# A change to a kernel

A Trainium2 kernel in raw Bass. Each change is traced through the code before it is run; then its result is given, and at the end why.

## The inputs

The reference program's inputs, by name, type and shape:

~~~text
L0_attn_x: float32 [4, 512, 128]
L0_attn_ln_g: float32 [128]
L0_attn_ln_b: float32 [128]
L0_attn_mh_g: float32 [8, 64]
L0_attn_mh_b: float32 [8, 64]
L0_attn_W_up_l: float32 [256, 128]
L0_attn_b_up_l: float32 [256]
L0_attn_W_up_r: float32 [512, 128]
L0_attn_b_up_r: float32 [512]
L0_attn_W_down: float32 [128, 512]
L0_attn_b_down: float32 [128]
L0_attn_conv_w: float32 [4]
L0_attn_conv_b: float32 []
L0_attn_W_skip: float32 [512, 256]
L0_attn_b_skip: float32 [512]
L0_attn_W_i: float32 [8, 256]
L0_attn_b_i: float32 [8]
L0_attn_W_f: float32 [8, 256]
L0_attn_b_f: float32 [8]
L0_attn_W_o: float32 [512, 256]
L0_attn_b_o: float32 [512]
L0_attn_W_q: float32 [512, 256]
L0_attn_b_q: float32 [512]
L0_attn_W_k: float32 [512, 256]
L0_attn_b_k: float32 [512]
L0_attn_W_v: float32 [512, 256]
L0_attn_b_v: float32 [512]
L0_ffn_w_router: float32 [128, 8]
L0_ffn_w1: float32 [8, 128, 512]
L0_ffn_b1: float32 [8, 512]
L0_ffn_w2: float32 [8, 512, 128]
L0_ffn_b2: float32 [8, 128]
~~~

## The kernel

This version passes the check below. Parts that the changes do not touch are left out, as marked.

~~~python
from contextlib import ExitStack
import concourse.bass as bass
from concourse import mybir
F32 = mybir.dt.float32
BF16 = mybir.dt.bfloat16
I32 = mybir.dt.int32
U32 = mybir.dt.uint32
ALU = mybir.AluOpType
ACT = mybir.ActivationFunctionType
AX_X = mybir.AxisListType.X
P = 128
D = 128
NT = 16
NB = 4
NC = 4
S = NC * P
NE = 8
F = 512
# ... lines 19 to 23 left out
H = 8
HD = 64
HID = H * HD
NP_ = H // 2
CAP = 15.0
NEG = -1.0e30
CONST = {}
# ... lines 31 to 37 left out
NCOL = 21
ROW = {"bv": 0, "bo": 512, "br": 1024, "bsk": 1536, "mhb": 2048, "mhg": 2560, "bdown": 3072, "cw": 3200, "cb": 3204}
NROW = 3205
class Steps:
    def __init__(self, eng, sem):
        self.eng, self.sem, self.base, self.n = eng, sem, 0, 0
    def did(self, ins):
        ins.then_inc(self.sem, 1)
        self.n += 1
    def do(self, ins):
        self.did(ins)
        self.eng.wait_ge(self.sem, self.base + self.n)
    def settle(self):
        self.eng.wait_ge(self.sem, self.base + self.n)
    def loop(self, i, per):
        self.before = self.base + self.n
# ... lines 54 to 57 left out
def macaron(nc, x, consts, colpack, rowpack, w_router, w1, w2, b2, wul, wult, wurt, wqt, wkt, wskt, wvt, wot,
# ... lines 59 to 63 left out
    with ExitStack() as ctx:
        def sb(name, shape, dt=F32):
            return ctx.enter_context(nc.sbuf_tensor(name, shape, dt))
        def sem(name):
            return ctx.enter_context(nc.semaphore(name))
        bank = [ctx.enter_context(nc.psum_tensor(f"bank{i}", [P, 512], F32)) for i in range(8)]
# ... lines 70 to 72 left out
        ROWS = sb("ROWS", [P, NROW])
# ... lines 74 to 80 left out
        WURT = sb("WURT", [P, HID])
        WQT = sb("WQT", [P, 2, HID])
        WKT = sb("WKT", [P, 2, HID])
        WSKT = sb("WSKT", [P, 2, HID])
        WVT = sb("WVT", [P, 2, HID])
        WOT = sb("WOT", [P, 2, HID])
        WVF = sb("WVF", [P, HID])
        WOF = sb("WOF", [P, HID])
        WIFT = sb("WIFT", [P, 2, 40])
        WDT = sb("WDT", [P, FC, D])
        HBX = sb("HBX", [P, 2])
        BSH = sb("BSH", [P, 2, 4])
        IDB = sb("IDB", [P, P], BF16)
        MASKB = sb("MASKB", [P, 512], BF16)
        BULB = sb("BULB", [P, 2, P])
        BIAS3 = sb("BIAS3", [65, 4 * HID], BF16)
        BMID = sb("BMID", [1, 4 * HID], BF16)
        ONES3 = sb("ONES3", [65, P], BF16)
        SEL3 = sb("SEL3", [72, H * P], BF16)
        def const(name):
            a, w = CONST[name]
            return K[:, a:a + w]
        def row(name, w):
            return ROWS[:, ROW[name]:ROW[name] + w]
        def col(name, i=0, lo=0, hi=P):
            return COLS[lo:hi, COL[name] + i:COL[name] + i + 1]
        ident = const("ident")
# ... lines 108 to 129 left out
        HT = sb("HT", [P, 2, FC, P])
        YB = sb("YB", [P, RING, D])
        QKT = sb("QKT", [P, 8, 512])
        QT, KT = QKT[:, 0:4, :], QKT[:, 4:8, :]
# ... lines 134 to 137 left out
        SA = sb("SA", [P, 4, 6])
        LA = sb("LA", [P, 12, 4])
        XT = sb("XT", [P, 512])
        YH = XNT[:, 0:2, :]
        TH = XNT[:, 2:4, :]
        XC = sb("XC", [P, 2, 512])
        TIF = sb("TIF", [40, 512])
        F15 = sb("F15", [H, 512])
        FS = sb("FS", [H, 512])
        GT = sb("GT", [96, 512])
        MM = sb("MM", [H, 512])
        MMID = sb("MMID", [H, 512], BF16)
        M3 = sb("M3", [72, 512], BF16)
        MIN = sb("MIN", [H, NC + 1])
# ... lines 152 to 161 stand in the diff
        GR = xn_flat[:, 2 * HID:4 * HID].rearrange("p (i n) -> p i n", i=2)
        SK = HT[:, :, :, :].rearrange("p i c t -> p i (c t)")
        DT = WVT[:, :, :].rearrange("p i (m t) -> p i m t", t=P)
        PT = WOT[:, :, :].rearrange("p i (m t) -> p i m t", t=P)
        w1r_flat = W1R[:, :, :].rearrange("p i n -> p (i n)")
# ... lines 167 to 178 stand in the diff
        fill_made, slots_filled, out_stored = sem("fill_made"), sem("slots_filled"), sem("out_stored")
        dve_step, pool_step = sem("dve_step"), sem("pool_step")
        def per_ffn(name):
            return [sem(f"{name}_{f}") for f in range(2)]
        def per_ffn_ring(name, n=RING):
            return [[sem(f"{name}_{f}_{i}") for i in range(n)] for f in range(2)]
# ... lines 185 to 194 left out
        folds_ready, fold_full, fold_copied = sem("folds_ready"), sem("fold_full"), sem("fold_copied")
        attn_consts = sem("attn_consts")
        a_var, a_rstd, z_ready, u_ready = sem("a_var"), sem("a_rstd"), sem("z_ready"), sem("u_ready")
        a_var2, a_rstd2, ubd_ready = sem("a_var2"), sem("a_rstd2"), sem("ubd_ready")
        pj_full, pj_free = sem("pj_full"), [sem(f"pj_free_{i}") for i in range(2)]
        tr_full, tr_free = sem("tr_full"), sem("tr_free")
# ... lines 201 to 207 stand in the diff
        TR, DM = bank[2], bank[3]
# ... lines 209 to 226 stand in the diff
            return tr_full, tr_at(b, use)
        block = ctx.enter_context(nc.Block())
        def over_blocks(eng, turn):
            for j in range(RING):
                turn(j, j, 0, True)
            with eng.Fori(1, NBLK // RING) as n:
# ... lines 233 to 278 left out
        def _(pool):
            g = nc.gpsimd
            step = Steps(pool, pool_step)
# ... lines 282 to 302 left out
            def norms(b):
                pool.wait_ge(a_var, b + 1)
                g.tensor_tensor(LA[:, 5, :], LA[:, 4, :], MHALF[:, 0:4], ALU.pow).then_inc(a_rstd, 1)
                pool.wait_ge(a_var2, b + 1)
                g.tensor_tensor(LA[:, 8, :], LA[:, 7, :], MHALF[:, 0:4], ALU.pow).then_inc(a_rstd2, 1)
                pool.wait_ge(z_ready, b + 1)
                g.tensor_tensor(UB[:, :, :], UB[:, :, :],
                                row("bdown", D).unsqueeze(1).to_broadcast([P, 4, D]), ALU.add).then_inc(ubd_ready, 1)
# ... lines 311 to 337 left out
        def _(act):
# ... lines 339 to 343 left out
            def ffn(f):
# ... lines 345 to 349 left out
                if f == 0:
                    for i, dst in enumerate((WVF, WOF)):
                        act.wait_ge(fold_full, 2 * i + 1)
                        a.activation(dst[:, :], bank[4 + 2 * i][:, :], ACT.Copy).then_inc(fold_copied, 1)
                def x_block(k, j):
                    act.wait_ge(xbt_full[f], k + 1)
                    a.activation(XBT[:, j % 2, :], bank[j % 2][:, 0:P], ACT.Copy).then_inc(xbt_copied[f], 1)
                def relu(k, j):
                    act.wait_ge(h_full[f], 2 * k + 1)
                    for c in range(2):
                        ins = a.activation(HT[:, j % 2, c, :], bank[2 + j % 2][:, c * P:(c + 1) * P], ACT.Relu,
                                           bias=W1R[:, j % 2, F + c:F + c + 1])
# ... lines 362 to 371 left out
            def head_in(b):
                act.wait_ge(pj_full, b * NPJ + 1)
                a.activation(XT[:, :], PJ[0][:, :], ACT.Identity, scale=col("g"), bias=col("b")).then_inc(pj_free[0], 1)
            def head_silu(b):
                act.wait_ge(xc_ready, b + 1)
                for j in range(2):
                    act.wait_ge(pj_full, b * NPJ + 2 + j)
                    a.activation(YH[:, j, :], PJ[(1 + j) % 2][:, :], ACT.Identity, scale=0.5,
                                 bias=HBX[:, j:j + 1]).then_inc(pj_free[(1 + j) % 2], 1)
                act.wait_ge(*pj_read_at(b, 1))
                act.wait_ge(*pj_read_at(b, 2))
                a.activation(TH, YH, ACT.Tanh).then_inc(tanh_ready, 1)
            def head_gates(b):
                act.wait_ge(pj_full, b * NPJ + 4)
# ... lines 386 to 461 stand in the diff
            ffn(1)
        @block.tensor
        def _(pe):
            t_ = nc.tensor
            def mm(o, l, r, start=True, stop=True):
                return t_.matmul(o, l, r, start=start, stop=stop, skip_group_check=True)
            def ffn(f):
# ... lines 469 to 485 left out
                mm(bank[3][:, P:2 * P], const("ones"), oh).then_inc(ranks_full[f], 1)
# ... lines 487 to 535 left out
            def pj_wait(b, u):
                pe.wait_ge(pj_free[u % 2], b * (NPJ // 2) + u // 2 + 1)
                return PJ[u % 2]
            def tr_wait(b, use):
                pe.wait_ge(tr_free, tr_at(b, use))
                return TR
            def head_z(b):
                pe.wait_ge(z_ready, b + 1)
                dst = pj_wait(b, 0)
                for j in range(4):
                    ins = t_.transpose(dst[:, j * P:(j + 1) * P], ZB[:, j, :], ident)
                ins.then_inc(pj_full, 1)
            def head_x(b):
# ... lines 549 to 627 stand in the diff
                dst = tr_wait(b, f"o{c}")
                for m in range(4):
                    ins = t_.transpose(dst[:, m * P:(m + 1) * P], OUT[:, m * P:(m + 1) * P], ident)
                ins.then_inc(tr_full, 1)
                dst = tr_wait(b, f"d{c}")
# ... lines 633 to 662 stand in the diff
            ffn(1)
        @block.vector
        def _(dve):
            v = nc.vector
            step = Steps(dve, dve_step)
            do, did = step.do, step.did
            def bc(ap, shape):
                return ap.unsqueeze(len(ap.shape)).to_broadcast(shape)
# ... lines 671 to 679 left out
            def combine(f, q):
                dve.wait_ge(y_loaded[f][q], 16)
                for t in range(4 * q, 4 * q + 4):
                    v.scalar_tensor_tensor(out=X[:, t, :], in0=YG[:, t, :], scalar=RT[:, 3, t:t + 1],
                                           in1=X[:, t, :], op0=ALU.mult, op1=ALU.add).then_inc(ffn_done[f], 1)
                dve.wait_ge(ffn_done[f], 4 * q + 4)
            def ffn(f):
# ... lines 687 to 692 left out
                v.tensor_scalar(LNA[:, 4, :], LNA[:, 3, :], 1e-5, None, ALU.add).then_inc(var_ready[f], 1)
                dve.wait_ge(rstd_ready[f], 1)
                for t in range(NT):
                    v.tensor_scalar(XN[:, t, 0:D], X[:, t, :], LNA[:, 0, t:t + 1], LNA[:, 5, t:t + 1],
                                    ALU.subtract, ALU.mult).then_inc(xn_ready[f], 1)
# ... lines 698 to 782 left out
            def attn_setup():
# ... lines 784 to 800 left out
                                   row("cw", 4).unsqueeze(1).to_broadcast([P, 2, 4]), ALU.mult))
                do(v.tensor_reduce(HBX[:, :], BSH[:, :, :], AX_X, ALU.add))
                did(v.tensor_scalar(HBX[:, :], HBX[:, :], row("cb", 1), 0.5, ALU.add, ALU.mult))
                did(v.tensor_scalar(WKT[:, :, :], WKT[:, :, :], HD ** -0.5, None, ALU.mult))
                did(v.tensor_scalar(COLS[:, COL["bk"]:COL["bk"] + 4], COLS[:, COL["bk"]:COL["bk"] + 4],
                                    HD ** -0.5, None, ALU.mult))
# ... lines 807 to 813 stand in the diff
                    did(v.tensor_tensor(row(name, HID), bank[5 + 2 * i][:, :], row(name, HID), ALU.add))
                rows = ROWS[0:1, 0:4 * HID]
                step.settle()
                do(v.tensor_copy(BIAS3[0:1, :], rows))
                do(v.tensor_tensor(rows, rows, BIAS3[0:1, :], ALU.subtract))
                do(v.tensor_copy(BMID[:, :], rows))
                did(v.tensor_copy(BIAS3[32:33, :], BMID[:, :]))
# ... lines 821 to 827 stand in the diff
                dve.wait_ge(attn_consts, 1)
            def norms(b):
                for j in range(4):
                    did(v.bn_stats(SA[:, j, :], X[:, bass.ds(b * 4 + j, 1), :].rearrange("p a d -> p (a d)")))
                step.settle()
                moments(SA, LA, D)
                v.tensor_scalar(LA[:, 4, :], LA[:, 3, :], 1e-5, None, ALU.add).then_inc(a_var, 1)
                xs = X[:, bass.ds(b * 4, 4), :]
                did(v.tensor_tensor(UB[:, :, :], xs, bc(LA[:, 0, :], [P, 4, D]), ALU.subtract))
                dve.wait_ge(a_rstd, b + 1)
                do(v.tensor_tensor(LA[:, 6, :], LA[:, 5, :], LA[:, 5, :], ALU.mult))
                do(v.tensor_tensor(LA[:, 6, :], LA[:, 6, :], LA[:, 3, :], ALU.mult))
                v.tensor_scalar(LA[:, 7, :], LA[:, 6, :], 1e-6, None, ALU.add).then_inc(a_var2, 1)
                v.tensor_tensor(UB[:, :, :], UB[:, :, :], bc(LA[:, 5, :], [P, 4, D]), ALU.mult).then_inc(u_ready, 1)
                dve.wait_ge(u_ready, b + 1)
                dve.wait_ge(a_rstd2, b + 1)
                v.tensor_tensor(ZB[:, :, :], UB[:, :, :], bc(LA[:, 8, :], [P, 4, D]), ALU.mult).then_inc(z_ready, 1)
            def add_u(b):
                xs = X[:, bass.ds(b * 4, 4), :]
                dve.wait_ge(ubd_ready, b + 1)
                do(v.tensor_tensor(xs, xs, UB[:, :, :], ALU.add))
            def silu(b):
                dve.wait_ge(tanh_ready, b + 1)
                v.scalar_tensor_tensor(out=XC[:, :, :], in0=TH, scalar=1.0, in1=YH,
                                       op0=ALU.add, op1=ALU.mult).then_inc(xc_ready, 1)
            def reset_state():
                did(v.memset(CS[:, :, 0:HD], 0.0))
                v.memset(CS[:, :, HD:HD + 1], 1.0).then_inc(cs_ready, 1)
            def gates(b):
                dve.wait_ge(*pj_read_at(b, 3))
# ... lines 858 to 860 left out
                                          op0=ALU.mult, op1=ALU.subtract))
                for c in range(NC):
                    at = slice(c * P, (c + 1) * P)
                    do(v.tensor_tensor_scan(MM[:, at], GT[0:H, at], GT[0:H, at], MIN[:, c:c + 1], ALU.max, ALU.max))
                    if c < NC - 1:
                        last = slice((c + 1) * P - 1, (c + 1) * P)
# ... lines 867 to 928 stand in the diff
                                          op0=ALU.add, op1=ALU.mult))
                do(v.tensor_reduce(HS[:, 0, :], H2[:, :, :], AX_X, ALU.add))
                do(v.tensor_scalar(HS[:, 0, :], HS[:, 0, :], 1.0 / HD, None, ALU.mult))
                v.tensor_tensor(H2[:, :, :], H2[:, :, :], bc(HS[:, 0, :], [P, H, HD]), ALU.subtract)\
                 .then_inc(cen_ready, 1)
            def variance(b, c):
                dve.wait_ge(sq_ready, b * NC + c + 1)
                do(v.tensor_reduce(HS[:, 1, :], SQ[:, :, :], AX_X, ALU.add))
                v.tensor_scalar(HS[:, 2, :], HS[:, 1, :], 1.0 / HD, 1e-6, ALU.mult, ALU.add).then_inc(hvar_ready, 1)
            def gate(b, c):
                dve.wait_ge(hn_ready, b * NC + c + 2)
                dve.wait_ge(*pj_read_at(b, pj_use(c, "r")))
                v.tensor_tensor(OUT[:, :], H2[:, :, :].rearrange("p h d -> p (h d)"), GR[:, c % 2, :], ALU.mult)\
                 .then_inc(outg_ready, 1)
            def update_x(b, c):
# ... lines 944 to 995 stand in the diff
            step.looped(NB - 1)
            sequence(NB - 1, True)
            dve.wait_ge(*tr_read_at(NB - 1, "d3"))
            ffn(1)
def _shape_constants(np):
    k = np.zeros((P, NCONST), np.float32)
    def put(name, a):
        at, w = CONST[name]
# ... lines 1004 to 1021 left out
def kernel(**inputs):
# ... lines 1023 to 1029 left out
    cols = np.zeros((P, NCOL), np.float32)
# ... lines 1031 to 1039 left out
    rows = np.concatenate([a["b_v"], a["b_o"], a["b_up_r"], a["b_skip"], a["mh_b"].ravel(), a["mh_g"].ravel(),
# ... lines 1041 to 1061 left out
~~~

## The check

Each version is built for the chip and then run in the instruction-level simulator with its race detector on. The run must end, and the outputs must be finite and agree with the reference within bounds. A version can fail by a data race, a semaphore race, a deadlock, NaN or inf, wrong values, a read of memory that it has not written, or a refusal by the build. The simulator fills memory that was never written with NaN and refuses most reads of bytes that still belong to an earlier tile.

## Change 1, to the kernel above

~~~diff
--- before.py
+++ after.py
@@ -152,10 +152,14 @@
         G3 = sb("G3", [H, NC])
         G3M = sb("G3M", [H, NC, NP_])
         AC = sb("AC", [P, NC, H])
-        E12 = sb("E12", [P, NC, 2, H])
+        EW = sb("EW", [P, NC, H])
         DEC = sb("DEC", [P, NC, NP_])
-        KW = sb("KW", [P, H, HD])
-        VX = sb("VX", [P, H, HD + 1])
+        MINM = sb("MINM", [H, NC, NP_])
+        MINB = sb("MINB", [P, NC, NP_])
+        E1 = sb("E1", [P, NP_, P])
+        QS = sb("QS", [P, NP_, P])
+        KW = sb("KW", [P, 2, H, HD])
+        VX = sb("VX", [P, 2, H, HD + 1])
         RTH = sb("RTH", [P, HID])
         xn_flat = XN[:, :, :].rearrange("p t w -> p (t w)")
         OT = xn_flat[:, 0:2 * HID].rearrange("p (i n) -> p i n", i=2)
@@ -167,12 +171,11 @@
         H2 = w1r_flat[:, 0:HID].rearrange("p (h d) -> p h d", h=H)
         SQ = w1r_flat[:, HID:2 * HID].rearrange("p (h d) -> p h d", h=H)
         CS = sb("CS", [P, NP_, HD + 1])
-        HN = sb("HN", [P, H, HD + 1])
-        DN = sb("DN", [P, 2, H])
+        DN = sb("DN", [P, 2, 2, NP_])
         HS = sb("HS", [P, 4, H])
         OUT = sb("OUT", [P, HID])
         OUTT = sb("OUTT", [P, FC, P])
-        CREDIT = sb("CREDIT", [1, 9])
+        CREDIT = sb("CREDIT", [1, 10])
         x_loaded = [sem(f"x_loaded_{q}") for q in range(4)]
         consts_loaded, cols_loaded = sem("consts_loaded"), sem("cols_loaded")
         ffn_loaded, attn_loaded = sem("ffn_loaded"), sem("attn_loaded")
@@ -201,7 +204,7 @@
         tanh_ready, xc_ready, rows_ready = sem("tanh_ready"), sem("xc_ready"), sem("rows_ready")
         rth_ready, m3_ready = sem("rth_ready"), sem("m3_ready")
         dm_full, decay_ready, st_full, pt_ready = sem("dm_full"), sem("decay_ready"), sem("st_full"), sem("pt_ready")
-        hv_full, hv_read, cs_ready = sem("hv_full"), sem("hv_read"), sem("cs_ready")
+        hv_full, hv_read, cs_ready, qs_ready = sem("hv_full"), sem("hv_read"), sem("cs_ready"), sem("qs_ready")
         cen_ready, sq_ready, hvar_ready = sem("cen_ready"), sem("sq_ready"), sem("hvar_ready")
         hn_ready, outg_ready = sem("hn_ready"), sem("outg_ready")
         PJ = bank[0:2]
@@ -209,18 +212,14 @@
         SB = bank[4:6]
         NB_ = bank[6:8]
         NPJ = 12 + 4 * NC
-        TR_USES = ["g", "k0", "o-1", "d-1", "u0", "k1", "u1", "k2", "o0", "d0", "u2", "k3", "o1", "d1", "o2", "d2"]
+        TR_USES = ["g", "k0", "k1", "u0", "k2", "u1", "o0", "d0", "k3", "u2", "o1", "d1", "o2", "d2", "o3", "d3"]
         NTR = len(TR_USES)
         def pj_use(c, what):
             return 12 + 4 * c + "vors".index(what)
         def pj_read_at(b, u):
             return pj_free[u % 2], b * (NPJ // 2) + u // 2 + 2
         def tr_at(b, use):
-            last = use in ("o3", "d3")
-            n = TR_USES.index(use[0] + "-1" if last else use) + 1
-            if isinstance(b, int) and (use in ("g", "k0") and b == 0 or last and b == NB - 1):
-                return b * NTR + n if b == 0 else (b + 1) * NTR + n - 4
-            return (b + last) * NTR + n - 2
+            return b * NTR + TR_USES.index(use) + 1
         def tr_read_at(b, use):
             return tr_free, tr_at(b, use) + 1
         def tr_full_at(b, use):
@@ -386,76 +385,102 @@
                 a.activation(TIF[0:H, :], PJ[1][0:H, :], ACT.Tanh, scale=1.0 / CAP, bias=col("bif", 0, 0, H))
                 a.activation(TIF[32:32 + H, :], PJ[1][32:32 + H, :], ACT.Tanh, scale=1.0 / CAP,
                              bias=col("bif", 0, 32, 32 + H)).then_inc(pj_free[1], 1)
-            def head_qk(b):
-                for m in range(8):
-                    act.wait_ge(pj_full, b * NPJ + 5 + m)
-                    a.activation(QKT[:, m, :], PJ[m % 2][:, :], ACT.Identity, bias=col("bq", m))\
-                     .then_inc(pj_free[m % 2], 1)
+            def head_qk(b, m):
+                act.wait_ge(pj_full, b * NPJ + 5 + m)
+                a.activation(QKT[:, m, :], PJ[m % 2][:, :], ACT.Identity, bias=col("bq", m))\
+                 .then_inc(pj_free[m % 2], 1)
+            def head_columns(b):
                 act.wait_ge(*tr_full_at(b, "g"))
-                cols = TR[:, 0:NC * 96].rearrange("p (c q r) -> p c q r", c=NC, q=3)
-                a.activation(AC[:, :, :], cols[:, :, 0, 0:H], ACT.Copy)
-                a.activation(E12[:, :, :, :], cols[:, :, 1:3, 0:H], ACT.Exp)
-                a.activation(DEC[:, :, :], TR[:, 384:384 + NC * NP_].rearrange("p (c m) -> p c m", c=NC), ACT.Exp)\
-                    .then_inc(tr_free, 1)
+                cols = TR[:, 0:NC * 96].rearrange("p (c r) -> p c r", c=NC)
+                per_chunk = TR[:, 384:384 + 2 * NC * NP_].rearrange("p (i c m) -> p i c m", i=2, c=NC)
+                a.activation(AC[:, :, :], cols[:, :, 0:H], ACT.Copy)
+                a.activation(EW[:, :, :], cols[:, :, 64:64 + H], ACT.Exp)
+                a.activation(MINB[:, :, :], per_chunk[:, 1], ACT.Copy)
+                a.activation(DEC[:, :, :], per_chunk[:, 0], ACT.Exp).then_inc(tr_free, 1)
                 act.wait_ge(*tr_read_at(b, "g"))
-            def take(b, c):
-                act.wait_ge(pj_full, b * NPJ + pj_use(c, "v") + 1)
-                a.activation(VX[:, :, 0:HD], PJ[0][:, :].rearrange("p (h d) -> p h d", h=H), ACT.Copy)\
-                    .then_inc(pj_free[0], 1)
-                act.wait_ge(pj_full, b * NPJ + pj_use(c, "o") + 1)
-                a.activation(OT[:, c % 2, :], PJ[1][:, :], ACT.Tanh, scale=0.5).then_inc(pj_free[1], 1)
-                act.wait_ge(pj_full, b * NPJ + pj_use(c, "r") + 1)
-                a.activation(RTH[:, :], PJ[0][:, :], ACT.Tanh, scale=0.5).then_inc(rth_ready, 1)
-                act.wait_ge(pj_full, b * NPJ + pj_use(c, "s") + 1)
-                if not (isinstance(b, int) and b * NC + c == 0):
-                    act.wait_ge(hn_ready, b * NC + c)
-                a.activation(SK[:, c % 2, :], PJ[1][:, :], ACT.Copy).then_inc(pj_free[1], 1)
-            def decays(b, c):
+            def take(b, c, what):
+                u = pj_use(c, what)
+                act.wait_ge(pj_full, b * NPJ + u + 1)
+                if what == "v":
+                    a.activation(VX[:, c % 2, :, 0:HD], PJ[0][:, :].rearrange("p (h d) -> p h d", h=H), ACT.Copy)\
+                        .then_inc(pj_free[0], 1)
+                elif what == "o":
+                    a.activation(OT[:, c % 2, :], PJ[1][:, :], ACT.Tanh, scale=0.5).then_inc(pj_free[1], 1)
+                elif what == "r":
+                    a.activation(RTH[:, :], PJ[0][:, :], ACT.Tanh, scale=0.5).then_inc(rth_ready, 1)
+                else:
+                    if not (isinstance(b, int) and b * NC + c == 0):
+                        act.wait_ge(hn_ready, b * NC + c)
+                    a.activation(SK[:, c % 2, :], PJ[1][:, :], ACT.Copy).then_inc(pj_free[1], 1)
+            def decays(b, c, hf):
                 n = b * NC + c
                 act.wait_ge(pt_ready, 2 * n + 1)
-                for hf in range(2):
-                    act.wait_ge(dm_full, 2 * n + hf + 1)
-                    for m in range(4):
-                        h = 2 * m + hf
-                        ins = a.activation(DT[:, hf, m, :], DM[:, m * P:(m + 1) * P], ACT.Exp, bias=AC[:, c, h:h + 1])
-                    ins.then_inc(decay_ready, 1)
+                act.wait_ge(dm_full, 3 * n + hf + 1)
+                for m in range(4):
+                    h = 2 * m + hf
+                    ins = a.activation(DT[:, hf, m, :], DM[:, m * P:(m + 1) * P], ACT.Exp, bias=AC[:, c, h:h + 1])
+                ins.then_inc(decay_ready, 1)
+            def state_decays(b, c):
+                n = b * NC + c
+                act.wait_ge(qs_ready, n + 1)
+                act.wait_ge(dm_full, 3 * n + 3)
+                for m in range(4):
+                    ins = a.activation(E1[:, m, :], DM[:, m * P:(m + 1) * P], ACT.Exp, bias=MINB[:, c, m:m + 1])
+                ins.then_inc(decay_ready, 1)
             def squares(b, c):
                 act.wait_ge(cen_ready, b * NC + c + 1)
                 a.activation(SQ[:, :, :], H2[:, :, :], ACT.Square).then_inc(sq_ready, 1)
             def out_t(b, c):
                 act.wait_ge(*tr_full_at(b, f"o{c}"))
                 a.activation(OUTT[:, :, :].rearrange("p m t -> p (m t)"), TR[:, :], ACT.Copy).then_inc(tr_free, 1)
+            def chunk(b, c, last):
+                nxt = (b, c + 1) if c < NC - 1 else None
+                decays(b, c, 0)
+                if c:
+                    squares(b, c - 1)
+                if nxt:
+                    take(*nxt, "v")
+                decays(b, c, 1)
+                if nxt:
+                    take(*nxt, "o")
+                elif not last:
+                    head_gates(b + 1)
+                state_decays(b, c)
+                if nxt:
+                    take(*nxt, "r")
+                    take(*nxt, "s")
+                if c == 2 and not last:
+                    head_in(b + 1)
+                    head_silu(b + 1)
+                if c in (1, 2):
+                    out_t(b, c - 1)
             def sequence(b, last):
-                decays(b, 0)
-                take(b, 1)
-                decays(b, 1)
-                squares(b, 0)
-                take(b, 2)
-                out_t(b, 0)
-                decays(b, 2)
-                squares(b, 1)
-                take(b, 3)
+                for c in range(NC):
+                    chunk(b, c, last)
                 if not last:
-                    head_in(b + 1)
-                out_t(b, 1)
+                    for m in range(3):
+                        head_qk(b + 1, m)
+                squares(b, 3)
                 if not last:
-                    head_silu(b + 1)
-                decays(b, 3)
-                squares(b, 2)
+                    head_qk(b + 1, 3)
                 out_t(b, 2)
                 if not last:
-                    head_gates(b + 1)
-                squares(b, 3)
+                    for m in range(4, 8):
+                        head_qk(b + 1, m)
+                out_t(b, 3)
                 if not last:
-                    head_qk(b + 1)
-                    take(b + 1, 0)
-                out_t(b, 3)
+                    head_columns(b + 1)
+                    for what in "vors":
+                        take(b + 1, 0, what)
             ffn(0)
             head_in(0)
             head_silu(0)
             head_gates(0)
-            head_qk(0)
-            take(0, 0)
+            for m in range(8):
+                head_qk(0, m)
+            head_columns(0)
+            for what in "vors":
+                take(0, 0, what)
             with act.Fori(0, NB - 1) as b:
                 sequence(b, False)
             sequence(NB - 1, True)
@@ -549,79 +574,93 @@
                 pe.wait_ge(*pj_read_at(b, 0))
                 for j in range(2):
                     mm(pj_wait(b, 1 + j)[:, :], WCT[:, j * P:(j + 1) * P], XT[:, :]).then_inc(pj_full, 1)
-            def head_rest(b):
+            def head_gates(b):
                 pe.wait_ge(xc_ready, b + 2)
                 dst = pj_wait(b, 3)
                 for j in range(2):
                     ins = mm(dst[0:40, :], WIFT[:, j, :], XC[:, j, :], j == 0, j == 1)
                 ins.then_inc(pj_full, 1)
-                for w, u0 in ((WQT, 4), (WKT, 8)):
-                    for m in range(4):
-                        dst = pj_wait(b, u0 + m)
-                        for j in range(2):
-                            ins = mm(dst[:, :], w[:, j, m * P:(m + 1) * P], XC[:, j, :], j == 0, j == 1)
-                        ins.then_inc(pj_full, 1)
+            def head_qk(b, w, u0):
+                for m in range(4):
+                    dst = pj_wait(b, u0 + m)
+                    for j in range(2):
+                        ins = mm(dst[:, :], w[:, j, m * P:(m + 1) * P], XC[:, j, :], j == 0, j == 1)
+                    ins.then_inc(pj_full, 1)
+            def head_columns(b):
                 pe.wait_ge(rows_ready, b + 1)
                 dst = tr_wait(b, "g")
                 for c in range(NC):
                     t_.transpose(dst[:, c * 96:(c + 1) * 96], GT[:, c * P:(c + 1) * P], ident[0:96, 0:96])
-                mm(dst[:, 384:384 + NC * NP_], const("decl")[0:H, :], G3M[:, :, :].rearrange("p c m -> p (c m)"))\
-                    .then_inc(tr_full, 1)
-            def project(b, c):
-                at = slice(c * P, (c + 1) * P)
+                for i, per_chunk in enumerate((G3M, MINM)):
+                    ins = mm(dst[:, 384 + i * NC * NP_:384 + (i + 1) * NC * NP_], const("decl")[0:H, :],
+                             per_chunk[:, :, :].rearrange("p c m -> p (c m)"))
+                ins.then_inc(tr_full, 1)
+            def k_tokens(b, c):
                 if c == 0:
                     pe.wait_ge(*pj_read_at(b, 10))
                     pe.wait_ge(*pj_read_at(b, 11))
                 dst = tr_wait(b, f"k{c}")
                 for m in range(4):
-                    ins = t_.transpose(dst[:, m * P:(m + 1) * P], KT[:, m, at], ident)
+                    ins = t_.transpose(dst[:, m * P:(m + 1) * P], KT[:, m, c * P:(c + 1) * P], ident)
                 ins.then_inc(tr_full, 1)
-                for i, (what, parts) in enumerate((("v", [(XT[:, at], WVF[:, :])]), ("o", [(XT[:, at], WOF[:, :])]),
-                                                   ("r", [(XT[:, at], WURT[:, :])]),
-                                                   ("s", [(XC[:, j, at], WSKT[:, j, :]) for j in range(2)]))):
-                    dst = pj_wait(b, pj_use(c, what))
-                    mm(dst[:, :], ONES3[:, :], BIAS3[:, i * HID:(i + 1) * HID], True, False)
-                    for x_, w_ in parts:
-                        ins = mm(dst[:, :], x_, w_, False, x_ is parts[-1][0])
-                    ins.then_inc(pj_full, 1)
-            def attend(b, c):
-                n = b * NC + c
+            def project(b, c, what):
                 at = slice(c * P, (c + 1) * P)
-                if c == 0:
-                    pe.wait_ge(m3_ready, b + 1)
-                    pe.wait_ge(*tr_read_at(b, "g"))
+                i = "vors".index(what)
+                parts = {"v": [(XT[:, at], WVF[:, :])], "o": [(XT[:, at], WOF[:, :])], "r": [(XT[:, at], WURT[:, :])],
+                         "s": [(XC[:, j, at], WSKT[:, j, :]) for j in range(2)]}[what]
+                dst = pj_wait(b, pj_use(c, what))
+                mm(dst[:, :], ONES3[:, :], BIAS3[:, i * HID:(i + 1) * HID], True, False)
+                for x_, w_ in parts:
+                    ins = mm(dst[:, :], x_, w_, False, x_ is parts[-1][0])
+                ins.then_inc(pj_full, 1)
+            def decays(b, c, hf):
+                pe.wait_ge(decay_ready, 3 * (b * NC + c) + hf + 1)
+                mm(DM[:, :], IDB[:, :], MASKB[:, :], True, False)
+                for m in range(4):
+                    h = 2 * m + hf
+                    ins = mm(DM[:, m * P:(m + 1) * P], SEL3[:, h * P:(h + 1) * P], M3[:, c * P:(c + 1) * P],
+                             False, m == 3)
+                ins.then_inc(dm_full, 1)
+            def state_decays(b, c):
+                pe.wait_ge(decay_ready, 3 * (b * NC + c) + 3)
+                for m in range(4):
+                    ins = mm(DM[:, m * P:(m + 1) * P], SEL3[:, 2 * m * P + HD:2 * m * P + HD + P],
+                             M3[:, c * P:(c + 1) * P])
+                ins.then_inc(dm_full, 1)
+            def scores(b, c):
                 for hf in range(2):
                     rows = slice(hf * HD, (hf + 1) * HD)
-                    pe.wait_ge(decay_ready, 2 * n + hf + 1)
-                    mm(DM[:, :], IDB[:, :], MASKB[:, :], True, False)
                     for m in range(4):
-                        h = 2 * m + hf
-                        ins = mm(DM[:, m * P:(m + 1) * P], SEL3[:, h * P:(h + 1) * P], M3[:, at], False, m == 3)
-                    ins.then_inc(dm_full, 1)
-                    pe.wait_ge(hv_read, 2 * n + 1)
-                    for m in range(4):
-                        ins = mm(SB[hf][:, m * P:(m + 1) * P], KT[rows, m, at], QT[rows, m, at])
+                        ins = mm(SB[hf][:, m * P:(m + 1) * P], KT[rows, m, c * P:(c + 1) * P],
+                                 QT[rows, m, c * P:(c + 1) * P])
                     ins.then_inc(st_full, 1)
+            def from_state(b, c):
+                n = b * NC + c
                 if c == 0:
                     pe.wait_ge(cs_ready, b + 1)
                 else:
                     pe.wait_ge(*tr_read_at(b, f"u{c - 1}"))
+                pe.wait_ge(hv_read, n + 1)
+                pe.wait_ge(qs_ready, n + 2)
                 for hf in range(2):
                     rows = slice(hf * HD, (hf + 1) * HD)
                     for m in range(4):
-                        mm(NB_[hf][:, m * 65:(m + 1) * 65], QT[rows, m, at], CS[rows, m, :])
+                        mm(NB_[hf][:, m * 65:(m + 1) * 65], QS[rows, m, :], CS[rows, m, :], m == 0, False)
+            def to_state(b, c):
                 pe.wait_ge(*pj_read_at(b, pj_use(c, "v")))
-                if c < NC - 1:
-                    pe.wait_ge(*tr_read_at(b, f"k{c}"))
-                    dst = tr_wait(b, f"u{c}")
-                    for h in range(H):
-                        rows = slice((h % 2) * HD, (h % 2 + 1) * HD)
-                        ins = mm(dst[rows, (h // 2) * 65:(h // 2 + 1) * 65], KW[:, h, :], VX[:, h, :])
-                    ins.then_inc(tr_full, 1)
+                pe.wait_ge(*tr_read_at(b, f"k{c}"))
+                dst = tr_wait(b, f"u{c}")
+                for h in range(H):
+                    rows = slice((h % 2) * HD, (h % 2 + 1) * HD)
+                    ins = mm(dst[rows, (h // 2) * 65:(h // 2 + 1) * 65], KW[:, c % 2, h, :], VX[:, c % 2, h, :])
+                ins.then_inc(tr_full, 1)
+            def values(b, c):
+                pe.wait_ge(*pj_read_at(b, pj_use(c, "v")))
                 for hf in range(2):
-                    pe.wait_ge(pt_ready, 2 * n + hf + 2)
+                    pe.wait_ge(pt_ready, 2 * (b * NC + c) + hf + 2)
                     for m in range(4):
-                        ins = mm(SB[hf][:, m * 65:(m + 1) * 65], PT[:, hf, m, :], VX[:, 2 * m + hf, :])
+                        ins = mm(NB_[hf][:, m * 65:(m + 1) * 65], PT[:, hf, m, :], VX[:, c % 2, 2 * m + hf, :],
+                                 False, True)
                     ins.then_inc(hv_full, 1)
             def finish(b, c):
                 pe.wait_ge(outg_ready, b * NC + c + 2)
@@ -633,30 +672,57 @@
                 for m in range(4):
                     ins = mm(dst[:, 0:D], OUTT[:, m, :], WDT[:, m, :], m == 0, m == 3)
                 ins.then_inc(tr_full, 1)
+            def chunk(b, c, last):
+                more = c < NC - 1
+                if c == 0:
+                    pe.wait_ge(m3_ready, b + 1)
+                decays(b, c, 0)
+                scores(b, c)
+                if more:
+                    k_tokens(b, c + 1)
+                    project(b, c + 1, "v")
+                decays(b, c, 1)
+                if more:
+                    project(b, c + 1, "o")
+                state_decays(b, c)
+                if more:
+                    project(b, c + 1, "r")
+                    project(b, c + 1, "s")
+                elif not last:
+                    head_gates(b + 1)
+                if c == 2 and not last:
+                    head_z(b + 1)
+                from_state(b, c)
+                if more:
+                    to_state(b, c)
+                if c == 2 and not last:
+                    head_x(b + 1)
+                values(b, c)
+                if c in (1, 2):
+                    finish(b, c - 1)
             def sequence(b, last):
-                attend(b, 0)
-                project(b, 1)
-                attend(b, 1)
-                project(b, 2)
-                finish(b, 0)
-                attend(b, 2)
-                project(b, 3)
+                for c in range(NC):
+                    chunk(b, c, last)
                 if not last:
-                    head_z(b + 1)
-                finish(b, 1)
-                if not last:
-                    head_x(b + 1)
-                attend(b, 3)
+                    head_qk(b + 1, WQT, 4)
                 finish(b, 2)
                 if not last:
-                    head_rest(b + 1)
-                    project(b + 1, 0)
+                    head_qk(b + 1, WKT, 8)
                 finish(b, 3)
+                if not last:
+                    first_chunk(b + 1)
+            def first_chunk(b):
+                head_columns(b)
+                k_tokens(b, 0)
+                for what in "vors":
+                    project(b, 0, what)
             ffn(0)
             head_z(0)
             head_x(0)
-            head_rest(0)
-            project(0, 0)
+            head_gates(0)
+            head_qk(0, WQT, 4)
+            head_qk(0, WKT, 8)
+            first_chunk(0)
             with pe.Fori(0, NB - 1) as b:
                 sequence(b, False)
             sequence(NB - 1, True)
@@ -807,7 +873,7 @@
                 did(v.tensor_scalar(WDT[:, :, :], WDT[:, :, :], 0.5, None, ALU.mult))
                 did(v.tensor_scalar(col("bif"), col("bif"), 1.0 / CAP, None, ALU.mult))
                 did(v.tensor_tensor(row("bsk", HID), row("bsk", HID), row("mhb", HID), ALU.add))
-                did(v.memset(VX[:, :, :], 1.0))
+                did(v.memset(VX[:, :, :, :], 1.0))
                 did(v.memset(GT[:, :], 0.0))
                 for i, name in enumerate(("bv", "bo")):
                     dve.wait_ge(fold_full, 2 * i + 2)
@@ -821,7 +887,7 @@
                 do(v.tensor_tensor(rows, rows, BMID[:, :], ALU.subtract))
                 did(v.tensor_copy(BIAS3[64:65, :], rows))
                 for i, s in enumerate((*pj_free, tr_free, xc_ready, pt_ready, decay_ready, hv_read,
-                                       outg_ready, hn_ready)):
+                                       outg_ready, hn_ready, qs_ready)):
                     v.memset(CREDIT[:, i:i + 1], 0.0).then_inc(s, 1)
                 step.settle()
                 v.memset(MIN[:, :], 0.0).then_inc(attn_consts, 1)
@@ -867,62 +933,63 @@
                         do(v.tensor_tensor(MIN[:, c + 1:c + 2], FS[:, last], MM[:, last], ALU.add))
                 m4 = MM[:, :].rearrange("p (c t) -> p c t", c=NC)
                 a4 = GT[0:H, :].rearrange("p (c t) -> p c t", c=NC)
-                did(v.tensor_tensor(GT[32:32 + H, :].rearrange("p (c t) -> p c t", c=NC),
-                                    bc(MIN[:, 0:NC], [H, NC, P]), m4, ALU.subtract))
                 did(v.tensor_tensor(GT[64:64 + H, :].rearrange("p (c t) -> p c t", c=NC), a4,
                                     bc(m4[:, :, P - 1], [H, NC, P]), ALU.subtract))
                 do(v.tensor_tensor(G3[:, :], MIN[:, 0:NC], m4[:, :, P - 1], ALU.subtract))
-                v.tensor_tensor(G3M[:, :, :], bc(G3[:, :], [H, NC, NP_]),
-                                const("decr")[0:H, :].unsqueeze(1).to_broadcast([H, NC, NP_]), ALU.mult)\
-                    .then_inc(rows_ready, 1)
+                heads = const("decr")[0:H, :].unsqueeze(1).to_broadcast([H, NC, NP_])
+                did(v.tensor_tensor(G3M[:, :, :], bc(G3[:, :], [H, NC, NP_]), heads, ALU.mult))
+                do(v.tensor_tensor(MINM[:, :, :], bc(MIN[:, 0:NC], [H, NC, NP_]), heads, ALU.mult))
+                v.memset(CREDIT[:, 0:1], 0.0).then_inc(rows_ready, 1)
                 do(v.tensor_copy(M3[0:H, :], MM[:, :]))
                 do(v.tensor_tensor(MM[:, :], MM[:, :], M3[0:H, :], ALU.subtract))
                 do(v.tensor_copy(MMID[:, :], MM[:, :]))
                 did(v.tensor_copy(M3[32:32 + H, :], MMID[:, :]))
                 do(v.tensor_tensor(MM[:, :], MM[:, :], MMID[:, :], ALU.subtract))
                 v.tensor_copy(M3[64:64 + H, :], MM[:, :]).then_inc(m3_ready, 1)
-            def take(b, c):
+            def take_k(b, c):
                 if c == 0:
                     dve.wait_ge(*tr_read_at(b, "g"))
                 dve.wait_ge(*tr_full_at(b, f"k{c}"))
-                v.tensor_tensor(KW[:, :, :], TR[:, :].rearrange("p (h d) -> p h d", h=H),
-                                bc(E12[:, c, 1, :], [P, H, HD]), ALU.mult).then_inc(tr_free, 1)
+                v.tensor_tensor(KW[:, c % 2, :, :], TR[:, :].rearrange("p (h d) -> p h d", h=H),
+                                bc(EW[:, c, :], [P, H, HD]), ALU.mult).then_inc(tr_free, 1)
+            def take_r(b, c):
                 dve.wait_ge(rth_ready, b * NC + c + 1)
                 if not (isinstance(b, int) and b * NC + c == 0):
                     dve.wait_ge(outg_ready, b * NC + c)
                 v.scalar_tensor_tensor(out=GR[:, c % 2, :], in0=RTH[:, :], scalar=1.0, in1=PJ[0][:, :],
                                        op0=ALU.add, op1=ALU.mult).then_inc(pj_free[0], 1)
-            def weigh(b, c):
+            def weigh(b, c, hf):
                 n = b * NC + c
-                for hf in range(2):
-                    dve.wait_ge(st_full, 2 * n + hf + 1)
-                    dve.wait_ge(decay_ready, 2 * n + hf + 2)
-                    v.tensor_tensor(PT[:, hf, :, :].rearrange("p m t -> p (m t)"), SB[hf][:, :],
-                                    DT[:, hf, :, :].rearrange("p m t -> p (m t)"), ALU.mult).then_inc(pt_ready, 1)
-            def collect(b, c):
+                dve.wait_ge(st_full, 2 * n + hf + 1)
+                dve.wait_ge(decay_ready, 3 * n + hf + 2)
+                v.tensor_tensor(PT[:, hf, :, :].rearrange("p m t -> p (m t)"), SB[hf][:, :],
+                                DT[:, hf, :, :].rearrange("p m t -> p (m t)"), ALU.mult).then_inc(pt_ready, 1)
+            def scale_q(b, c):
                 n = b * NC + c
-                hn = HN[:, :, :].rearrange("p (m two) d -> p two m d", two=2)
-                e1 = E12[:, c, 0, :].rearrange("p (m two) -> p two m", two=2)
+                dve.wait_ge(decay_ready, 3 * n + 4)
+                v.tensor_tensor(QS[:, :, :], QT[:, :, c * P:(c + 1) * P], E1[:, :, :], ALU.mult).then_inc(qs_ready, 1)
+            def new_state(b, c):
+                dve.wait_ge(*tr_full_at(b, f"u{c}"))
+                if c == 0:
+                    dve.wait_ge(cs_ready, b + 1)
+                do(v.tensor_tensor(CS[:, :, :], CS[:, :, :], bc(DEC[:, c, :], [P, NP_, HD + 1]), ALU.mult))
+                v.tensor_tensor(CS[:, :, :], CS[:, :, :], TR[:, 0:260].rearrange("p (m d) -> p m d", m=4),
+                                ALU.add).then_inc(tr_free, 1)
+                dve.wait_ge(*tr_read_at(b, f"u{c}"))
+            def centre(b, c):
+                n = b * NC + c
+                sums = [NB_[hf][:, 0:260].rearrange("p (m d) -> p m d", m=4) for hf in range(2)]
+                h2 = H2[:, :, :].rearrange("p (m two) d -> p two m d", two=2)
                 for hf in range(2):
                     dve.wait_ge(hv_full, 2 * n + hf + 1)
-                    do(v.tensor_tensor(hn[:, hf], NB_[hf][:, 0:260].rearrange("p (m d) -> p m d", m=4),
-                                       bc(e1[:, hf], [P, 4, HD + 1]), ALU.mult))
-                    v.tensor_tensor(hn[:, hf], hn[:, hf], SB[hf][:, 0:260].rearrange("p (m d) -> p m d", m=4),
-                                    ALU.add).then_inc(hv_read, 1)
-                if c < NC - 1:
-                    dve.wait_ge(*tr_full_at(b, f"u{c}"))
-                    if c == 0:
-                        dve.wait_ge(cs_ready, b + 1)
-                    do(v.tensor_tensor(CS[:, :, :], CS[:, :, :], bc(DEC[:, c, :], [P, NP_, HD + 1]), ALU.mult))
-                    v.tensor_tensor(CS[:, :, :], CS[:, :, :], TR[:, 0:260].rearrange("p (m d) -> p m d", m=4),
-                                    ALU.add).then_inc(tr_free, 1)
-                    dve.wait_ge(*tr_read_at(b, f"u{c}"))
-            def centre(b, c):
-                n = b * NC + c
-                dve.wait_ge(hv_read, 2 * n + 3)
-                do(v.tensor_scalar(DN[:, 0, :], HN[:, :, HD], 1.0, 2.0, ALU.max, ALU.mult))
-                do(v.reciprocal(DN[:, 1, :], DN[:, 0, :]))
-                do(v.tensor_tensor(H2[:, :, :], HN[:, :, 0:HD], bc(DN[:, 1, :], [P, H, HD]), ALU.mult))
+                    did(v.tensor_scalar(DN[:, 0, hf, :], sums[hf][:, :, HD], 1.0, 2.0, ALU.max, ALU.mult))
+                step.settle()
+                do(v.reciprocal(DN[:, 1, :, :], DN[:, 0, :, :]))
+                did(v.tensor_tensor(h2[:, 0], sums[0][:, :, 0:HD], bc(DN[:, 1, 0, :], [P, NP_, HD]), ALU.mult))
+                step.settle()
+                v.tensor_tensor(h2[:, 1], sums[1][:, :, 0:HD], bc(DN[:, 1, 1, :], [P, NP_, HD]), ALU.mult)\
+                 .then_inc(hv_read, 1)
+                dve.wait_ge(hv_read, n + 2)
                 dve.wait_ge(*pj_read_at(b, pj_use(c, "o")))
                 flat = H2[:, :, :].rearrange("p h d -> p (h d)")
                 do(v.scalar_tensor_tensor(out=flat, in0=OT[:, c % 2, :], scalar=1.0, in1=flat,
@@ -944,52 +1011,50 @@
                 dve.wait_ge(*tr_full_at(b, f"d{c}"))
                 t = X[:, bass.ds(b * 4 + c, 1), :].rearrange("p a d -> p (a d)")
                 v.tensor_tensor(t, t, TR[:, 0:D], ALU.add).then_inc(tr_free, 1)
+            def chunk(b, c, last):
+                more = c < NC - 1
+                weigh(b, c, 0)
+                if more:
+                    take_k(b, c + 1)
+                weigh(b, c, 1)
+                if c:
+                    variance(b, c - 1)
+                scale_q(b, c)
+                if c:
+                    gate(b, c - 1)
+                if more:
+                    take_r(b, c + 1)
+                    new_state(b, c)
+                if c == 2 and not last:
+                    silu(b + 1)
+                centre(b, c)
+                if c in (1, 2):
+                    update_x(b, c - 1)
+                if c == 1 and not last:
+                    norms(b + 1)
             def sequence(b, last):
-                weigh(b, 0)
-                collect(b, 0)
-                take(b, 1)
-                centre(b, 0)
-                weigh(b, 1)
-                variance(b, 0)
-                collect(b, 1)
-                gate(b, 0)
-                take(b, 2)
-                if not last:
-                    norms(b + 1)
-                centre(b, 1)
-                update_x(b, 0)
-                weigh(b, 2)
-                variance(b, 1)
-                collect(b, 2)
-                gate(b, 1)
-                take(b, 3)
-                if not last:
-                    add_u(b + 1)
-                centre(b, 2)
-                update_x(b, 1)
-                weigh(b, 3)
-                variance(b, 2)
-                collect(b, 3)
+                for c in range(NC):
+                    if c == 3 and not last:
+                        add_u(b + 1)
+                    chunk(b, c, last)
                 if not last:
                     reset_state()
-                    silu(b + 1)
-                gate(b, 2)
-                centre(b, 3)
-                update_x(b, 2)
-                if not last:
                     gates(b + 1)
                 variance(b, 3)
-                if not last:
-                    take(b + 1, 0)
+                update_x(b, 2)
                 gate(b, 3)
                 update_x(b, 3)
+                if not last:
+                    take_k(b + 1, 0)
+                    take_r(b + 1, 0)
             ffn(0)
             add_u(0)
             reset_state()
             silu(0)
             gates(0)
-            take(0, 0)
-            PER = 72
+            take_k(0, 0)
+            take_r(0, 0)
+            PER = 69
             with dve.Fori(0, NB - 1) as b:
                 step.loop(b, PER)
                 sequence(b, False)
~~~

### Trace

1. Hunks in order.
   - Buffers: `E12`→`EW`; new `MINM`, `MINB`, `E1`, `QS`; `KW` and `VX` get two slots; `HN` goes; `DN` is reshaped; `CREDIT` has 10 columns.
   - Semaphores: `qs_ready` is new; `TR_USES` is reordered and `tr_at` is linear.
   - ACT: `head_qk` per m, `head_columns`, `take` per kind, `decays` split, `state_decays`, `chunk`.
   - PE: the same split, with `from_state` and `values` both in `NB_` (banks 6, 7).
   - Setup: `VX` memset and credits.
   - DVE: gates, `scale_q`, `new_state`, `centre`, order, `PER` 72→69.

2. Is `PER = 69` right? `gates` loses the `GT[32:..]` did and gains did `G3M` and do `MINM`: +1. The old `collect` had two do per chunk: −8. The three `CS` do stay in `new_state`. `centre` had three do before the `OT` step; it now has two did for `DN`, do reciprocal, did `h2[:, 0]`: +4. 72+1−8+4 = 69.

3. TR order. PE issues g, k0; chunk 0: k1, u0; chunk 1: k2, u1, o0, d0; chunk 2: k3, u2, o1, d1; then o2, d2, o3, d3. That is `TR_USES`, 16 entries. With one credit, `b * NTR + index + 1` is the count of earlier frees plus one. The last wait, d3 with b=3, is 48+16+1 = 65 = 1+64. The next g follows `finish(b, 3)`.

4. PJ order. `NPJ` is 28. PE issues v, o, r, s per chunk; s of chunk 3 (use 27) comes before `head_z(b+1)`, then x, gates, q, k, v. Thus `pj_full` counts stay in order, and each `pj_free` parity is serial because PE waits for the previous user of that bank.

5. DM, bank 3. PE waits `decay_ready` 3n+1, 3n+2, 3n+3; the credit plus three increments per chunk gives exactly these. ACT waits `dm_full` 3n+1..3n+3. For n=0: 1, 2, 3; for n=15: PE 46, 47, 48. Each PE write follows the ACT read before it, so there is no bank collision.

6. E1's contents. The slice `2*m*P+HD` of width P takes 64 columns of head 2m and 64 of head 2m+1; at m=3 it ends at 960 of 1024. That matches partition halves in `QT[rows, m]`. `MINB` goes through `decl` and `decr` as `DEC` does. The sign follows `decays`, where the same selector gives the exponent that `AC` is added to. Fresh starts clear bits only, and the four column ranges are disjoint, so the data survives.

7. Is scaling Q equivalent? The old code multiplied Q·CS by exp(MIN−M) after the matmul. Scaling row t of Q by it first gives the same sum, including column HD. `EW` takes rows 64.., the old index 1. `GT` rows 32..39 remain zero from `did(v.memset(GT[:, :], 0.0))`, so the transpose reads written bytes. TR columns end at 384+32 = 416.

8. Accumulation in `NB_`. `from_state` starts only at m == 0. The Trainium skill's PSUM page says a first matmul clears written-bits over the whole 2 KiB bank in its quadrants, so m=1..3 overwrite and `values` adds. Output is all 128 partitions, 260 columns. Row tiles 0 and 64 write different banks; `values` uses all rows. Nothing between them touches banks 6 and 7 (`to_state` is bank 2, `head_x` banks 0 and 1).

9. SB lost its `hv_read` wait before `scores`. Is anything left? The previous `values` waits `pt_ready` 2(n−1)+3 = 2n+1, meaning all earlier `weigh` are done, and PE issues in order. At n=0 the `decay_ready` credit follows the fold reads of banks 5 and 7, and PE's `relu_dve` waits in `ffn(0)` cover the later `relu` reads of banks 4 and 5. Closed.

10. `NB_` reuse: `hv_read, n + 1` with the credit means n `centre` reads finished. In `centre`, `step.settle()` stands before the incrementing instruction, so both banks have been read; `n + 2` is then met by its own increment.

11. QS and E1. `scale_q` waits 3n+4 = the credit plus all three of chunk n. Could it overwrite QS while `from_state(n-1)` reads? That `decay_ready` needs `dm_full` 3n+3, issued on PE after `from_state(n-1)`; the TensorE page has matmuls complete in program order. E1 is guarded by `qs_ready, n + 1`. `from_state` waits n+2.

12. Slots. `VX[(c+1)%2]` was last read by `values(c-1)`; `take v` waits for a projection issued later on PE. `KW` likewise through k(c+1). CS: `new_state` waits u{c}, issued after `from_state(c)`; `reset_state` follows `centre(3)`, which waits `hv_full`. `OT` slot c+1 was read in `centre(c-1)`; ACT `squares(c-1)` waits `cen_ready` first. `OUT`: `gate(2)` follows `update_x(1)`, and `gate(3)` follows `update_x(2)`.

13. Block-boundary reuse. `head_qk(b+1)` writes QKT after projections issued behind chunk 3, whose `from_state` waited for `scale_q`. `gates(b+1)` rewrites `M3` after `scale_q(3)` waited on E1, hence after the DM matmuls. `XC` is rewritten by `silu(b+1)` after `head_x`, behind `project(b, 3, "s")`.

14. Does chunk 2 deadlock? PE `head_z` needs `norms` (DVE, end of chunk 1) and r3 freed by `take_r`, which stands after `gate(1)`. `gate(1)` needs `squares(1)` and `variance(1)`, both early in chunk 2, and Pool. Pool's sequence is left out; the old DVE order, with `gate(0)` before `norms` and `variance(1)` after, already forces Pool to do norms between its heads 0 and 1, which the new order also meets. `silu` needs `head_x`, which follows `to_state(2)` and needs, among others, k2, k3 and u1, all freed before.

15. Chunk 3 and the tail. ACT `head_gates(b+1)` precedes `state_decays(3)`; PE issues `state_decays` first, whose wait is on decays hf 1, already done. `head_gates` needs `silu(b+1)` from chunk 2. Then Q m=0..2, `squares(3)`, m=3, `out_t(2)`, K, `out_t(3)` matches PE's Q, `finish(2)`, K, `finish(3)`. DVE `update_x(2)` precedes `gate(3)`, as d2 precedes o3.

16. Operands. `centre` and `new_state` have one PSUM tensor input each; `scale_q` has two SBUF inputs starting at partition 0; `MINM` inputs both start at 0. Ten credits match ten columns. The later `CREDIT[:, 0:1]` memset follows `do(... MINM ...)`, which waits for all counted steps, so `rows_ready` covers `G3M`, `MINM` and `GT`. Net growth is about 6 KiB per partition; the total cannot be formed from the printed lines.

17. Weighing. No fault was found. The riskiest new access is `values` adding onto `from_state` in one bank; `m == 0` as the only start closes it, and `hv_read, n + 1` closes its reuse. What remains is unseen: Pool order, the aliases of `UB` and `ZB`, and space. The forecast is a pass.

Verdict before the run: it passes the check (chance of passing: 85 in 100).

### Result

The version passed the check.

## Why change 1 passed

A near version deadlocked:

~~~text
DeadlockException: Deadlock detected!
simulate(): machine quiescent with 26 timeline(s) still parked — deadlock:
  core 0 I-1121: parked on SemWait { wait: SyncWait { sync_type: semaphore, id: 197, ant_name: Some("tr_full"), wait_mode: sem_ge_reg, wait_value: None, wait_reg: Some("Activation_tmp_1118") }, receive_overhead_ns: 8 }
  core 0 I-148: parked on SemWait { wait: SyncWait { sync_type: semaphore, id: 136, ant_name: Some("scattered_1"), wait_mode: sem_ge_imm, wait_value: Some(256), wait_reg: None }, receive_overhead_ns: 0 }
[cut]
~~~

From that version to this one (the hunks that bear on the fault; 5 others are left out):

~~~diff
--- before.py
+++ after.py
@@ -1044,8 +1044,8 @@
                 update_x(b, 2)
                 gate(b, 3)
+                update_x(b, 3)
                 if not last:
                     take_k(b + 1, 0)
                     take_r(b + 1, 0)
-                update_x(b, 3)
             ffn(0)
             add_u(0)
~~~

All trips share one transpose bank, so `tr_wait` makes PE wait until every earlier use has been read. The most fragile point is the trip boundary. `first_chunk(b + 1)` writes "g" after `finish(b, 3)` wrote "d3", and for trip 1 `tr_at` gives 16 + 0 + 1 = 17. The credit plus the fifteen reads g to o3 makes 16; the seventeenth comes only from `update_x(b, 3)`. In this version that call stands before `take_k(b + 1, 0)`, so DVE frees "d3" first.

The near version put it after `take_k` and `take_r`. There `take_k` waits on `tr_read_at(b, "g")`, an increment that ACT makes after "g" is full; PE may not write "g" until DVE reads "d3"; and DVE stands in `take_k`. This closes on every schedule. The message shows I-1121 parked on `tr_full` with a register from Activation: likely `head_columns` waiting for "g". The park on `scattered_1` is likely only work of `ffn(1)` that is never reached.

The rule comes from the code: each engine runs its list in order, and one credit allows one outstanding use of the bank.

On a chip. No chip run of this version is shown, and a pass in the simulator leaves that open.

The trace in hindsight. The forecast was right. Step 3 came nearest: it checked PE's use order and noted "The next g follows `finish(b, 3)`". Step 15 matched `update_x(2)` with `gate(3)`, but no step placed `update_x(3)` against `take_k(b + 1, 0)` on DVE, the order that decides. Step 14 inferred Pool's order from the old kernel, step 7's zero rows and step 9's fold reads lean partly on left-out lines, and step 16 left the space total open; the pass shows that for this version none of these makes the check fail.

To carry over. When a single buffer with one credit is passed round several engines in a new order, check at the loop boundary that each reader's own program frees the last use before it waits for the first use of the next trip.
